# Splitting the Pool engine's third input quad between Pool and DVE for the early chunks, with new handoff semaphores and an extra staging copy into PB

A Trainium2 kernel in raw Bass, reviewed for correctness before it was run.

## The reference

~~~python
import numpy as np
import jax
import jax.numpy as jnp
def _softmax(x, axis=-1):
    return jax.nn.softmax(x, axis=axis)
def _gelu(x):
    return jax.nn.gelu(x, approximate=True)
def _silu(x):
    return jax.nn.silu(x)
def _sigmoid(x):
    return jax.nn.sigmoid(x)
def _layernorm(x, axis=-1, eps=1e-5):
    m = jnp.mean(x, axis=axis, keepdims=True)
    v = jnp.var(x, axis=axis, keepdims=True)
    return (x - m) / jnp.sqrt(v + eps)
def _scatter_add(tgt, idx, src, axis=0):
    return tgt.at[idx].add(src)
def _segment_sum(src, seg, n):
    return jax.ops.segment_sum(src, seg, n)
kernel_name = 'mk_conv_attn_hybrid_d2_conv_nchw96_bdef3e'
def setup_inputs(seed: int = 0):
    np.random.seed(seed)
    _w = jnp.asarray
    def _rec_inputs():
        import jax
        import jax.numpy as jnp
        _gk = jax.random.key(seed)
        x = -0.0005963 + 1.001 * jax.random.normal(jax.random.fold_in(_gk, 1), (8, 96, 64, 64), jnp.float32)
        return x
    x = _rec_inputs()
    def _L0_conv_setup():
        import jax, jax.numpy as jnp
        import numpy as np
        from jax import lax
        DIM = 96
        D_STATE = 16
        D_CONV = 4
        EXPAND = 2
        D_INNER = EXPAND * DIM
        DT_RANK = (DIM + 15) // 16
        EPS = 1e-05
        def _selective_scan(u, delta, A, Bm, Cm, Dp):
            dA = jnp.exp(delta[..., None] * A)
            dBu = delta[..., None] * Bm[:, :, None, :] * u[..., None]
            def step(h, inp):
                dA_t, dBu_t, C_t = inp
                h = dA_t * h + dBu_t
                y = jnp.einsum('ben,bn->be', h, C_t)
                return (h, y)
            h0 = jnp.zeros((u.shape[0], u.shape[2], A.shape[1]), u.dtype)
            _, ys = lax.scan(step, h0, (dA.transpose(1, 0, 2, 3), dBu.transpose(1, 0, 2, 3), Cm.transpose(1, 0, 2)))
            return ys.transpose(1, 0, 2) + u * Dp
        key = jax.random.key(seed)
        ks = jax.random.split(key, 10)
        def nrm(k, shape, scale=0.02):
            return jax.random.normal(k, shape, jnp.float32) * scale
        x = jax.random.normal(ks[0], (8, DIM, 64, 64), jnp.float32)
        in_proj_w = nrm(ks[1], (2 * D_INNER, DIM))
        conv_w = nrm(ks[2], (D_INNER, 1, D_CONV), 0.1)
        conv_b = nrm(ks[3], (D_INNER,), 0.01)
        x_proj_w = nrm(ks[4], (DT_RANK + 2 * D_STATE, D_INNER))
        dt_proj_w = nrm(ks[5], (D_INNER, DT_RANK), 0.1)
        dt_proj_b = jax.random.uniform(ks[6], (D_INNER,), jnp.float32, -5.0, -2.0)
        A_log = jnp.log(jnp.broadcast_to(jnp.arange(1, D_STATE + 1, dtype=jnp.float32), (D_INNER, D_STATE)))
        D = jnp.ones((D_INNER,), jnp.float32)
        out_proj_w = nrm(ks[7], (DIM, D_INNER))
        ln_gamma = jnp.ones((DIM,), jnp.float32)
        ln_beta = jnp.zeros((DIM,), jnp.float32)
        return {'x': x, 'in_proj_w': in_proj_w, 'conv_w': conv_w, 'conv_b': conv_b, 'x_proj_w': x_proj_w, 'dt_proj_w': dt_proj_w, 'dt_proj_b': dt_proj_b, 'A_log': A_log, 'D': D, 'out_proj_w': out_proj_w, 'ln_gamma': ln_gamma, 'ln_beta': ln_beta}
    _L0_conv_all = _L0_conv_setup()
    _L0_conv_in = {k: v for k, v in _L0_conv_all.items() if k in ('in_proj_w', 'conv_w', 'conv_b', 'x_proj_w', 'dt_proj_w', 'dt_proj_b', 'A_log', 'D', 'out_proj_w', 'ln_gamma', 'ln_beta', )}
    del _L0_conv_all
    def _L1_attn_setup():
        import jax, jax.numpy as jnp
        import numpy as np
        N_HEADS = 6
        key = jax.random.key(seed)
        ks = jax.random.split(key, 5)
        B, N, E = (4, 2048, 96)
        scale = 0.02
        return {'x': jax.random.normal(ks[0], (B, N, E), dtype=jnp.float32), 'Wqkv': jax.random.normal(ks[1], (E, 3 * E), dtype=jnp.float32) * scale, 'bqkv': jax.random.normal(ks[2], (3 * E,), dtype=jnp.float32) * scale, 'Wff': jax.random.normal(ks[3], (E, E), dtype=jnp.float32) * scale, 'bff': jax.random.normal(ks[4], (E,), dtype=jnp.float32) * scale}
    _L1_attn_all = _L1_attn_setup()
    _L1_attn_in = {k: v for k, v in _L1_attn_all.items() if k in ('Wqkv', 'bqkv', 'Wff', 'bff', )}
    del _L1_attn_all
    def _L1_ffn_setup():
        import jax, jax.numpy as jnp
        import numpy as np
        def _float_quantize(x, exp_bits, man_bits):
            bias = 2 ** (exp_bits - 1) - 1
            _, e = jnp.frexp(x)
            e = e - 1
            e = jnp.maximum(e, 1 - bias)
            scale = jnp.exp2((e - man_bits).astype(x.dtype))
            q = jnp.round(x / scale) * scale
            max_val = jnp.asarray((2.0 - 2.0 ** (-man_bits)) * 2.0 ** bias, x.dtype)
            q = jnp.where(jnp.abs(q) > max_val, jnp.sign(q) * jnp.inf, q)
            return jnp.where(x == 0, jnp.zeros_like(x), q)
        EXP_MUL, MAN_MUL = (5, 2)
        EXP_ACC, MAN_ACC = (5, 10)
        q_mul = lambda x: _float_quantize(x, EXP_MUL, MAN_MUL)
        q_acc = lambda x: _float_quantize(x, EXP_ACC, MAN_ACC)
        def _qlinear(x, W, b):
            y = q_acc(jnp.einsum('bsk,nk->bsn', q_mul(x), q_mul(W)))
            return q_acc(y + q_mul(b))
        key = jax.random.key(seed)
        ks = jax.random.split(key, 5)
        n_embd, hidden = (96, 4 * 96)
        B, S = (16, 4096)
        s_in = 1.0 / np.sqrt(n_embd)
        s_h = 1.0 / np.sqrt(hidden)
        return {'x': jax.random.normal(ks[0], (B, S, n_embd), jnp.float32), 'W1': jax.random.normal(ks[1], (hidden, n_embd), jnp.float32) * s_in, 'b1': jax.random.normal(ks[2], (hidden,), jnp.float32) * s_in, 'W2': jax.random.normal(ks[3], (n_embd, hidden), jnp.float32) * s_h, 'b2': jax.random.normal(ks[4], (n_embd,), jnp.float32) * s_h}
    _L1_ffn_all = _L1_ffn_setup()
    _L1_ffn_in = {k: v for k, v in _L1_ffn_all.items() if k in ('W1', 'b1', 'W2', 'b2', )}
    del _L1_ffn_all
    return {
        "x": x,
        "L0_conv_in_proj_w": _L0_conv_in["in_proj_w"],
        "L0_conv_conv_w": _L0_conv_in["conv_w"],
        "L0_conv_conv_b": _L0_conv_in["conv_b"],
        "L0_conv_x_proj_w": _L0_conv_in["x_proj_w"],
        "L0_conv_dt_proj_w": _L0_conv_in["dt_proj_w"],
        "L0_conv_dt_proj_b": _L0_conv_in["dt_proj_b"],
        "L0_conv_A_log": _L0_conv_in["A_log"],
        "L0_conv_D": _L0_conv_in["D"],
        "L0_conv_out_proj_w": _L0_conv_in["out_proj_w"],
        "L0_conv_ln_gamma": _L0_conv_in["ln_gamma"],
        "L0_conv_ln_beta": _L0_conv_in["ln_beta"],
        "L1_attn_Wqkv": _L1_attn_in["Wqkv"],
        "L1_attn_bqkv": _L1_attn_in["bqkv"],
        "L1_attn_Wff": _L1_attn_in["Wff"],
        "L1_attn_bff": _L1_attn_in["bff"],
        "L1_ffn_W1": _L1_ffn_in["W1"],
        "L1_ffn_b1": _L1_ffn_in["b1"],
        "L1_ffn_W2": _L1_ffn_in["W2"],
        "L1_ffn_b2": _L1_ffn_in["b2"],
    }
def reference(x, L0_conv_in_proj_w, L0_conv_conv_w, L0_conv_conv_b, L0_conv_x_proj_w, L0_conv_dt_proj_w, L0_conv_dt_proj_b, L0_conv_A_log, L0_conv_D, L0_conv_out_proj_w, L0_conv_ln_gamma, L0_conv_ln_beta, L1_attn_Wqkv, L1_attn_bqkv, L1_attn_Wff, L1_attn_bff, L1_ffn_W1, L1_ffn_b1, L1_ffn_W2, L1_ffn_b2):
    import jax
    import jax.numpy as jnp
    def _L0_conv_ref(x, in_proj_w, conv_w, conv_b, x_proj_w, dt_proj_w, dt_proj_b, A_log, D, out_proj_w, ln_gamma, ln_beta):
        import jax, jax.numpy as jnp
        import numpy as np
        from jax import lax
        DIM = 96
        D_STATE = 16
        D_CONV = 4
        EXPAND = 2
        D_INNER = EXPAND * DIM
        DT_RANK = (DIM + 15) // 16
        EPS = 1e-05
        def _selective_scan(u, delta, A, Bm, Cm, Dp):
            dA = jnp.exp(delta[..., None] * A)
            dBu = delta[..., None] * Bm[:, :, None, :] * u[..., None]
            def step(h, inp):
                dA_t, dBu_t, C_t = inp
                h = dA_t * h + dBu_t
                y = jnp.einsum('ben,bn->be', h, C_t)
                return (h, y)
            h0 = jnp.zeros((u.shape[0], u.shape[2], A.shape[1]), u.dtype)
            _, ys = lax.scan(step, h0, (dA.transpose(1, 0, 2, 3), dBu.transpose(1, 0, 2, 3), Cm.transpose(1, 0, 2)))
            return ys.transpose(1, 0, 2) + u * Dp
        B, C, H, W = x.shape
        L = H * W
        u = x.transpose(0, 2, 3, 1).reshape(B, L, C)
        xz = u @ in_proj_w.T
        xm, z = (xz[..., :D_INNER], xz[..., D_INNER:])
        xc = xm.transpose(0, 2, 1)
        xc = lax.conv_general_dilated(xc, conv_w, window_strides=(1,), padding=[(D_CONV - 1, 0)], dimension_numbers=('NCH', 'OIH', 'NCH'), feature_group_count=D_INNER) + conv_b[None, :, None]
        xm = jax.nn.silu(xc.transpose(0, 2, 1))
        dbl = xm @ x_proj_w.T
        dt = dbl[..., :DT_RANK]
        Bm = dbl[..., DT_RANK:DT_RANK + D_STATE]
        Cm = dbl[..., DT_RANK + D_STATE:]
        delta = jax.nn.softplus(dt @ dt_proj_w.T + dt_proj_b)
        A = -jnp.exp(A_log)
        y = _selective_scan(xm, delta, A, Bm, Cm, D)
        y = y * jax.nn.silu(z)
        out = y @ out_proj_w.T
        mu = out.mean(-1, keepdims=True)
        var = ((out - mu) ** 2).mean(-1, keepdims=True)
        out = (out - mu) * lax.rsqrt(var + EPS) * ln_gamma + ln_beta
        return out.reshape(B, H, W, C).transpose(0, 3, 1, 2)
    def _L1_attn_ref(x, Wqkv, bqkv, Wff, bff):
        import jax, jax.numpy as jnp
        import numpy as np
        N_HEADS = 6
        B, N, E = x.shape
        H = N_HEADS
        D = E // H
        qkv = x @ Wqkv + bqkv
        q, k, v = jnp.split(qkv, 3, axis=-1)
        q = q.reshape(B, N, H, D).transpose(0, 2, 1, 3)
        k = k.reshape(B, N, H, D).transpose(0, 2, 1, 3)
        v = v.reshape(B, N, H, D).transpose(0, 2, 1, 3)
        attn = jnp.einsum('bhnd,bhmd->bhnm', q, k) * D ** (-0.5)
        y = jnp.einsum('bhnm,bhmd->bhnd', attn, v)
        y = y.transpose(0, 2, 1, 3).reshape(B, N, E)
        return y @ Wff + bff
    def _L1_ffn_ref(x, W1, b1, W2, b2):
        import jax, jax.numpy as jnp
        import numpy as np
        def _float_quantize(x, exp_bits, man_bits):
            bias = 2 ** (exp_bits - 1) - 1
            _, e = jnp.frexp(x)
            e = e - 1
            e = jnp.maximum(e, 1 - bias)
            scale = jnp.exp2((e - man_bits).astype(x.dtype))
            q = jnp.round(x / scale) * scale
            max_val = jnp.asarray((2.0 - 2.0 ** (-man_bits)) * 2.0 ** bias, x.dtype)
            q = jnp.where(jnp.abs(q) > max_val, jnp.sign(q) * jnp.inf, q)
            return jnp.where(x == 0, jnp.zeros_like(x), q)
        EXP_MUL, MAN_MUL = (5, 2)
        EXP_ACC, MAN_ACC = (5, 10)
        q_mul = lambda x: _float_quantize(x, EXP_MUL, MAN_MUL)
        q_acc = lambda x: _float_quantize(x, EXP_ACC, MAN_ACC)
        def _qlinear(x, W, b):
            y = q_acc(jnp.einsum('bsk,nk->bsn', q_mul(x), q_mul(W)))
            return q_acc(y + q_mul(b))
        h = jax.nn.relu(_qlinear(x, W1, b1))
        y = _qlinear(h, W2, b2)
        return y
    def _gn(v, G=32, eps=1e-5):
        B_, C_, H_, W_ = v.shape
        g = v.reshape(B_, G, C_ // G, H_, W_)
        m = jnp.mean(g, axis=(2, 3, 4), keepdims=True)
        s = jnp.var(g, axis=(2, 3, 4), keepdims=True)
        return ((g - m) / jnp.sqrt(s + eps)).reshape(v.shape)
    def _ln_c(v, eps=1e-6):
        m = jnp.mean(v, axis=1, keepdims=True)
        s = jnp.var(v, axis=1, keepdims=True)
        return (v - m) / jnp.sqrt(s + eps)
    def _ln_t(v, eps=1e-5):
        m = jnp.mean(v, axis=-1, keepdims=True)
        s = jnp.var(v, axis=-1, keepdims=True)
        return (v - m) / jnp.sqrt(s + eps)
    def _to_tokens(v):
        B_, C_, H_, W_ = v.shape
        return v.reshape(B_, C_, H_ * W_).transpose(0, 2, 1)
    def _from_tokens(t, like):
        B_, C_, H_, W_ = like.shape
        return t.transpose(0, 2, 1).reshape(B_, C_, H_, W_)
    x = x + _L0_conv_ref(_gn(x), L0_conv_in_proj_w, L0_conv_conv_w, L0_conv_conv_b, L0_conv_x_proj_w, L0_conv_dt_proj_w, L0_conv_dt_proj_b, L0_conv_A_log, L0_conv_D, L0_conv_out_proj_w, L0_conv_ln_gamma, L0_conv_ln_beta)
    t = _to_tokens(x)
    t = t + _L1_attn_ref(_ln_t(t), L1_attn_Wqkv, L1_attn_bqkv, L1_attn_Wff, L1_attn_bff)
    t = t + _L1_ffn_ref(_ln_t(t), L1_ffn_W1, L1_ffn_b1, L1_ffn_W2, L1_ffn_b2)
    x = _from_tokens(t, x)
    return x
_drawn_inputs = setup_inputs
def setup_inputs(seed=0):
    import zlib
    import numpy as np
    out = dict(_drawn_inputs(seed))
    spreads = {'L0_conv_D': (1.0, 0.2), 'L0_conv_ln_gamma': (1.0, 0.2), 'L0_conv_ln_beta': (0.0, 0.1)}
    factors = {}
    for name, (base, spread) in spreads.items():
        noise = np.random.default_rng([zlib.crc32(name.encode()), seed]).standard_normal(out[name].shape)
        drawn = base * np.exp(spread * noise) if base else spread * noise
        out[name] = jnp.asarray(drawn.astype(out[name].dtype))
    for name, factor in factors.items():
        out[name] = (out[name] * factor).astype(out[name].dtype)
    return out
~~~

## The kernel before

This version passed the check below.

Parts that the change does not touch are left out, as marked.

~~~python
import numpy as np
import concourse.bass as bass
from concourse import mybir
from contextlib import ExitStack
B, C, L = 8, 96, 4096
INNER, STATE, TAPS, RANK = 192, 16, 4, 6
HEADS, HIDDEN = 6, 384
T = 512
CH = L // T
HALO = TAPS - 1
S = T + 1
LOW = 128
HIGH = INNER - LOW
NSUB = 4
QUADS = 6
QUAD = 4
BLOCKS = QUADS * QUAD
LEAD = 2
ROW = C * L // 128
GT = ROW // CH
FIRST = 3
ZS = 3
XS = 3
LINEAR = 40.0
H = T // 2
W2 = T + H
SPIN = 256
AHEAD = 2
ON = 5
LOWS = {0: (0, 0), 1: (0, 1), 2: (1, 0), 3: (1, 1)}
HIGHS = {4: 0, 5: 1}
BY_DVE = {0: 1, 1: 2, 3: 3}
BY_POOL = {2: 1, 4: 2, 5: 3}
NDBU = 3
NDA = 2
FEED_PE = [("apply", 0), ("up1", 4), ("down", 5), ("var", 2), ("up0", 3), ("up2", 3), ("cen", 1)]
FEED_ACT = [("hc1", 4), ("yc", 5), ("ln", 2), ("rs", 2), ("hc0", 3), ("sq", 1), ("hc2", 3)]
FEED_DVE = [("q8", 3), ("x2", 0), ("hb0", 4), ("hb2", 4), ("hb1", 4), ("h8", 4), ("yb", 5)]
OVER = 1
def build(nc, I, cols, out):
    f32, f16 = mybir.dt.float32, mybir.dt.float16
    fp8 = mybir.dt.float8e5
    ALU = mybir.AluOpType
    ACT = mybir.ActivationFunctionType
    AX = mybir.AxisListType
    ctx = ExitStack()
    with ctx:
        def sb(name, shape, dt=f32):
            return ctx.enter_context(nc.sbuf_tensor(name, shape, dt))
        def bank(name, n=1):
            return ctx.enter_context(nc.psum_tensor(name, [128, T] if n == 1 else [128, n, T], f32))
        def sem(name):
            return ctx.enter_context(nc.semaphore(name))
        LAST = B * CH - 1
# ... lines 55 to 57 left out
            def __add__(self, n):
                return Chunk(self.first, self.batch, self.c + n)
            def __sub__(self, n):
                return Chunk(self.first, self.batch, self.c - n)
        def known(k):
            return isinstance(k, int)
        def batch(k):
            return k // CH if known(k) else k.batch + k.c // CH
        def place(k):
            return (k if known(k) else k.c) % CH
        def there(k):
            return not known(k) or 0 <= k <= LAST
        def early(k):
            return not known(k) or 0 <= k <= LAST - CH
        def inside(k):
            return 0 <= k <= LAST - CH - OVER
        def later(k):
            return not known(k) or CH <= k <= LAST
        def ahead(k):
            return not known(k) or FIRST * CH <= k <= LAST
        def count(k, per, more=0):
            return k * per + more if known(k) else k.first[per] + (k.c * per + more)
        def kept(k):
            return count(k, 16, 16 * (CH + 2) + 16)
        class Progress:
            def __init__(self, name, per=1, exists=there):
                self.sem, self.per, self.exists = sem(name), per, exists
            def at(self, k, n=None):
                return count(k, self.per, LEAD * self.per + (self.per if n is None else n))
        class ByBatch(Progress):
            def at(self, k, n=None):
                return batch(k) * self.per + (LEAD * self.per + (self.per if n is None else n))
        class Ahead(Progress):
            def at(self, k):
                return count(k, 1, LEAD + 1 - FIRST * CH)
        R = sb("R", [128, QUADS, QUAD, S])
        flat = R[:, :, :, :].rearrange("p s q t -> p (s q t)")
# ... lines 95 to 109 left out
        W = pieces(kept_w, cols["kept"])
# ... lines 111 to 146 left out
        D = sb("D", [128, NDBU, QUAD, T + 1])[:, :, :, 0:T]
        bc_d = nc.dram_tensor("bc_d", (2, 2, STATE, T), f32).ap()
        lo_d = nc.dram_tensor("lo_d", (2, 2, 32, QUAD, T), f32).ap()
        hi_d = nc.dram_tensor("hi_d", (2, 2, 32, 2, T), f32).ap()
# ... lines 151 to 157 left out
        G = sb("G", [C + 1, C + 1])
# ... lines 159 to 162 left out
        MT = sb("MT", [C + 1, 2, 2, C])
        x1s = nc.dram_tensor("x1s", (B, C, L), f32).ap()
        ths = nc.dram_tensor("ths", (B, C, L), f32).ap()
# ... lines 166 to 171 left out
        h8 = sb("h8", [128, 3, T], fp8)
        y16 = sb("y16", [C, T], f16)
        DA = [bank(f"DA{n}") for n in range(NDA)]
        Y, PB, G0, G1, G2, G3 = bank("Y"), bank("PB"), bank("G0"), bank("G1"), bank("G2"), bank("G3")
        w_in, w_rest, once_in, cwb_in = sem("w_in"), sem("w_rest"), sem("once_in"), sem("cwb_in")
        w_act, w_dve = sem("w_act"), sem("w_dve")
        w_conv, w_fold, w_ready = sem("w_conv"), sem("w_fold"), sem("w_ready")
        gx_in = [sem("gx_in0"), sem("gx_in1"), sem("gx_in2"), sem("gx_in3")]
        g_stats = sem("g_stats")
        s_in = sem("s_in")
        passed = sem("passed")
        x_in, xq_in = sem("x_in"), sem("xq_in")
        bc_out, sp_out = sem("bc_out"), [sem("dl_out"), sem("du_out")]
        b_in = [sem("b_in0"), sem("b_in1")]
        c_in = [sem("c_in0"), sem("c_in1")]
        d_in = [sem("d_in0"), sem("d_in1")]
        u_in = [sem("u_in0"), sem("u_in1")]
        first_quad = sem("first_quad")
        soft_low, dl_low, du_low = sem("soft_low"), sem("dl_low"), sem("du_low")
        low_out = [sem("dl_low_out"), sem("du_low_out")]
        o_out, x1_out, th_out = sem("o_out"), sem("x1_out"), sem("th_out")
        x1_in, th_in = sem("x1_in"), sem("th_in")
        late_x, late_t = sem("late_x"), sem("late_t")
        normed = Progress("normed")
        gset = ByBatch("gset")
        gn_mean, gn_dev = Ahead("gn_mean"), Ahead("gn_dev")
        gn_aggr, gn_mm, gn_act = ByBatch("gn_aggr"), ByBatch("gn_mm", 2), ByBatch("gn_act", 6, later)
        front_mm = Progress("front_mm", 4)
        front_ev = Progress("front_ev", 4)
        silued = Progress("silued", 2)
        back_mm = Progress("back_mm", 3)
        st_done = Progress("st_done")
        sp_done = Progress("sp_done", 3)
        dl_done, du_done = Progress("dl_done"), Progress("du_done")
        exp_done = Progress("exp_done", BLOCKS)
        b_put = Progress("b_put", 3)
        dbu_d, dbu_p = Progress("dbu_d", 3), Progress("dbu_p", 3)
        scanned = Progress("scanned", BLOCKS)
        hc_done = Progress("hc_done", QUADS)
        summed = Progress("summed", QUADS)
        skipped = Progress("skipped")
        gated = Progress("gated", 2)
        post_mm = Progress("post_mm", 6)
        post_act = Progress("post_act", 5)
        post_ln = Progress("post_ln", 2)
        post_dve = Progress("post_dve", 4)
        fold_mm, fold_ev = ByBatch("fold_mm", 4), ByBatch("fold_ev", 4, early)
        f_apply, last_tokens = sem("f_apply"), sem("last_tokens")
        f_x2, f_cen, f_sq, f_var = (Progress(n, 1, inside) for n in ("f_x2", "f_cen", "f_sq", "f_var"))
        f_ln, f_rs, f_q8 = (Progress(n, 1, inside) for n in ("f_ln", "f_rs", "f_q8"))
        f_up, f_h16, f_hb, f_h8 = (
            Progress("f_up", 3, inside), Progress("f_h16", 3, inside), Progress("f_hb", 3, inside),
            Progress("f_h8", 1, inside))
        f_down, f_y16, f_yb, f_out = (Progress(n, 1, inside) for n in ("f_down", "f_y16", "f_yb", "f_out"))
        by_act = [normed, gset, gn_mean, gn_dev, gn_act, front_ev, silued, st_done, sp_done, b_put, exp_done, post_act,
                  post_ln, f_sq, f_ln, f_rs, f_h16, f_hb, f_h8, f_y16, f_yb]
        by_dve = [gn_aggr, dl_done, dbu_d, scanned, gated, post_dve, f_q8, f_out, fold_ev]
        by_pe = [gn_mm, front_mm, back_mm, summed, skipped, post_mm, fold_mm, f_x2, f_cen, f_var, f_up, f_down]
        by_pool = [du_done, dbu_p, hc_done]
        def credit(eng, sems):
            for s in sems:
                eng.sem_inc(s.sem, LEAD * s.per)
        block = ctx.enter_context(nc.Block())
        def own_wait(eng):
            eng.sem_inc(passed, 1)
        EXP_LN, SILU = "natural_log_exp_and_others", "silu_and_others"
        PERS = (1, 2, 3, 4, 5, 6, 16, BLOCKS, 32)
        def iterations(eng, iteration, begin=-AHEAD, end=LAST + 1 + ON):
            for g in range(begin, end):
                iteration(g)
        def freed(progress, k, n=None):
            if not progress.exists(k):
                return False
            nc.tensor.wait_ge(progress.sem, progress.at(k, n))
            return True
        def steps_to(k, s):
            return 2 if known(k) and k == 0 and s == 3 else 1
        def skewed(ks, steps, order):
            for s in range(len(ks) + max(lag for _, lag in order)):
                for name, lag in order:
                    if 0 <= s - lag < len(ks):
                        steps[name](ks[s - lag])
        LEFT = list(range(LAST + 1 - CH - OVER, LAST + 1))
        LATE_CEN, LATE_VAR, LATE_UP, LATE_APPLY, LATE_DOWN = (G0, G1), G2, (DA[0], DA[1], Y), PB, G3
        def x1_of(m):
            if known(m) and m == LAST:
                return x1[:, :]
            return xt[:, m % XS, :] if early(m) else tx[:, place(m), :]
        def tokens_of(m):
            if known(m) and m == LAST:
                return th[:, :]
            return tn1[:, m % 2, :] if early(m) else tn[:, place(m), :]
        def part(v):
            return slice(0, T) if v == 0 else slice(T, W2)
# ... lines 266 to 269 left out
        def high(buf):
            return buf[:, QUAD:QUADS, :].unsqueeze(1).to_broadcast([128, 2, 2, T])
        def shaped(quad, s):
            return quad if s in LOWS else quad.rearrange("p (w i) t -> p w i t", i=2)
# ... lines 274 to 281 left out
        def _(sp_eng):
# ... lines 283 to 322 left out
            def spill_bc(k):
                sp_eng.wait_ge(st_done.sem, st_done.at(k))
                if there(k - 2):
                    for n in range(2):
                        sp_eng.wait_ge(b_in[n], count(k - 2, 16, 16))
                        sp_eng.wait_ge(c_in[n], count(k - 2, 16, 16))
                sp_eng.dma_start(bc_d[place(k) % 2].rearrange("w n t -> (w n) t"),
                                 st[32:32 + 2 * STATE, :]).then_inc(bc_out, 16)
# ... lines 331 to 334 left out
            def spill(k, w):
                done, src, spread_in = ((dl_done, dl, d_in), (du_done, du, u_in))[w]
                p = place(k) % 2
                sp_eng.wait_ge(done.sem, done.at(k))
                if there(k - 2):
                    for n in range(2):
                        sp_eng.wait_ge(spread_in[n], count(k - 2, 16, 16))
                sp_eng.dma_start(lo_d[p, w].rearrange("e i t -> (e i) t"), src[:, part(0)]).then_inc(sp_out[w], 16)
                spill_high(p, w, src)
            def first_spills():
# ... lines 345 to 347 left out
                for w, done, src in ((0, dl_done, dl), (1, du_done, du)):
                    sp_eng.wait_ge(done.sem, done.at(0))
                    sp_eng.sem_inc(sp_out[w], 16)
                    spill_high(0, w, src)
            def copies(src, n):
                return src.rearrange("e i t -> e (i t)").unsqueeze(1).to_broadcast([32, NSUB, n * T])
            def spread(k, w, n, dst, landed):
# ... lines 355 to 357 left out
                else:
                    sp_eng.wait_ge(sp_out[w], count(k, 48, 48))
                if n == 0:
                    sp_eng.dma_start(dst[:, 0:QUAD, :], copies(lo_d[p, w], QUAD)).then_inc(landed[0], 16)
# ... lines 362 to 366 left out
            def spread_du(k, n):
                if n == 0:
                    sp_eng.wait_ge(dbu_d.sem, dbu_d.at(k - 1))
                sp_eng.wait_ge(dbu_p.sem, dbu_p.at(k - 1, 1 + 2 * n))
                spread(k, 1, n, us, u_in)
# ... lines 372 to 374 left out
            def load_b(k, n):
                sp_eng.wait_ge(bc_out, count(k, 16, 16))
                sp_eng.wait_ge(dbu_d.sem, dbu_d.at(k - 1, 2 + n))
                sp_eng.wait_ge(dbu_p.sem, dbu_p.at(k - 1, 2 + n))
                sp_eng.dma_start(Bs[:, n, :, :].rearrange("p w t -> p (w t)"),
                                 states(place(k) % 2, 0, n)).then_inc(b_in[n], 16)
            def load_c(k, n):
                sp_eng.wait_ge(bc_out, count(k, 16, 16))
                sp_eng.wait_ge(hc_done.sem, hc_done.at(k - 1, 5 + n))
                sp_eng.dma_start(Cs[:, n, :, :].rearrange("p w t -> p (w t)"),
# ... lines 385 to 403 left out
            def load_late():
                sp_eng.wait_ge(summed.sem, summed.at(LAST))
                sp_eng.wait_ge(x1_out, kept(LAST - 1))
                sp_eng.wait_ge(th_out, kept(LAST - 1))
                src = slice(0, (CH - 1) * T)
                sp_eng.dma_start(tx[:, 0:CH - 1, :], x1s[B - 1, :, src].rearrange("c (k t) -> c k t", t=T)).then_inc(late_x, 16)
                sp_eng.dma_start(tn[0:C, 0:CH - 1, :], ths[B - 1, :, src].rearrange("c (k t) -> c k t", t=T))\
                    .then_inc(late_t, 16)
# ... lines 412 to 462 left out
            for m in LEFT[OVER:]:
                sp_eng.wait_ge(f_out.sem, f_out.at(m))
                t = place(m) * T
                sp_eng.dma_start(out[batch(m), :, t:t + T], x1_of(m)).then_inc(o_out, 16)
            sp_eng.wait_ge(o_out, kept(LAST))
        @block.gpsimd
        def _(pool):
            credit(nc.gpsimd, by_pool)
            def first_delta_u():
                pool.wait_ge(dl_low, 1)
                pool.wait_ge(silued.sem, silued.at(0, 1))
                nc.gpsimd.tensor_tensor(du[:, part(0)], dl[:, part(0)], u[:, 0, part(0)], ALU.mult).then_inc(du_low, 1)
                pool.wait_ge(dl_done.sem, dl_done.at(0))
                nc.gpsimd.tensor_tensor(du[:, part(1)], dl[:, part(1)], u[:, 0, part(1)], ALU.mult).then_inc(du_done.sem, 1)
            def delta_u(k):
                if k == 0:
                    return first_delta_u()
                if k == 1:
                    pool.wait_ge(low_out[1], 16)
                pool.wait_ge(dl_done.sem, dl_done.at(k))
                pool.wait_ge(silued.sem, silued.at(k, 1))
                if there(k - 1):
                    pool.wait_ge(sp_out[1], count(k - 1, 48, 48))
                nc.gpsimd.tensor_tensor(du[:, :], dl[:, :], u[:, place(k) % 2, :], ALU.mult)\
                    .then_inc(du_done.sem, 1)
            def inputs(k, s, done=dbu_p.sem):
                pool.wait_ge(scanned.sem, scanned.at(k, QUAD * (s + 1 - NDBU)))
                pool.wait_ge(b_in[pair(s)], count(k, 16, 16))
                pool.wait_ge(u_in[0 if s in LOWS else 1], count(k, 16, 16))
                nc.gpsimd.tensor_tensor(shaped(D[:, s % NDBU, :, :], s), low(us, s) if s in LOWS else high(us),
                                        of_states(Bs, s), ALU.mult).then_inc(done, 1)
            def product(k, s):
                pool.wait_ge(scanned.sem, scanned.at(k, QUAD * (s + 1)))
                pool.wait_ge(c_in[pair(s)], count(k, 16, 16))
                nc.gpsimd.tensor_tensor(shaped(R[:, s, :, 0:T], s), shaped(R[:, s, :, 1:S], s), of_states(Cs, s),
                                        ALU.mult).then_inc(hc_done.sem, 1)
            def iteration(g):
                if there(g - 1):
                    product(g - 1, 5)
                if there(g):
                    if g == 0:
                        inputs(0, 1, first_quad)
                    inputs(g, 2)
                    product(g, 0)
                    inputs(g, 4)
                if there(g + 1):
                    delta_u(g + 1)
                if there(g):
# ... lines 511 to 516 left out
            def late_result(m):
                pool.wait_ge(f_yb.sem, f_yb.at(m))
                pool.wait_ge(f_x2.sem, f_x2.at(m))
                nc.gpsimd.tensor_tensor(x1_of(m), y16[:, :], x1_of(m), ALU.add).then_inc(f_out.sem, 1)
            for m in LEFT:
                late_result(m)
        @block.scalar
        def _(act):
# ... lines 525 to 532 left out
            def chunk_mean(k):
                act.wait_ge(s_in, count(k, 16, 16 - 16 * FIRST * CH))
                if place(k) == 0:
                    act.wait_ge(gn_aggr.sem, gn_aggr.at(k - CH))
                i, j = place(k) // 2, 3 * (place(k) % 2)
                nc.scalar.activation(xg[:, :], xg[:, :], ACT.Identity, scale=1.0 / GT,
# ... lines 539 to 570 left out
            def set_batch(k):
                act.wait_ge(gn_act.sem, gn_act.at(k))
                nc.scalar.copy(cgs[:, 0:1], gsc[:, :])
                nc.scalar.copy(cgs[:, 1:2], gsh[:, :]).then_inc(gset.sem, 1)
                act.wait_ge(gset.sem, gset.at(k))
            def norm(k):
                if place(k) == 0:
                    set_batch(k)
                act.wait_ge(x_in, count(k, 16, 16))
                lo = HALO if place(k) == 0 else 0
                if lo:
# ... lines 582 to 587 left out
            def evac(k, n, src, after):
# ... lines 589 to 595 left out
                else:
                    v = n - 1
                    nc.scalar.copy(raw[:, 1, part(v)], src[:, 0:T - H * v]).then_inc(front_ev.sem, 1)
            def silu_u(k, after=None):
                act.wait_ge(front_ev.sem, front_ev.at(k, after))
# ... lines 601 to 609 left out
            def state_rows(k, src):
                act.wait_ge(back_mm.sem, back_mm.at(k, 1))
                act.wait_ge(back_mm.sem, back_mm.at(k - 1))
                if there(k - 1):
                    act.wait_ge(bc_out, count(k - 1, 16, 16))
                nc.scalar.activation(st[:, :], src[:, :], ACT.Identity, bias=one_row).then_inc(st_done.sem, 1)
            def parts(k, v, src):
                act.wait_ge(back_mm.sem, back_mm.at(k, 2 + v))
                act.wait_ge(du_done.sem, du_done.at(k - 1))
                if there(k - 1):
                    act.wait_ge(sp_out[0], count(k - 1, 48, 48))
                if k == 1:
                    act.wait_ge(low_out[0], 16)
                nc.scalar.activation(dl[:, part(v)], src[:, 0:T - H * v], ACT.Exp).then_inc(sp_done.sem, 1)
            def softplus(k):
                act.wait_ge(sp_done.sem, sp_done.at(k, 2))
                nc.scalar.activation(dl[:, :], dl[:, :], ACT.Ln, bias=1.0).then_inc(sp_done.sem, 1)
            def put_b(k, s):
                if k == 0 and s == 1:
                    return
                h, w = LOWS[s]
                if s == 3 and place(k + 3) == 0 and later(k + 3):
                    act.wait_ge(gn_act.sem, gn_act.at(k + 3, 4))
                act.wait_ge(b_in[h], count(k, 16, 16))
                act.wait_ge(dbu_d.sem, dbu_d.at(k, BY_DVE[s] - steps_to(k, s)))
                nc.scalar.copy(PB[:, :], Bs[:, h, w, :]).then_inc(b_put.sem, steps_to(k, s))
            def decay(k, s, q):
                j = QUAD * s + q
                if q == 0:
                    act.wait_ge(d_in[0 if s in LOWS else 1], count(k, 16, 16))
                act.wait_ge(scanned.sem, scanned.at(k, j + 1 - NDA))
                i = q if s in LOWS else QUAD + q % 2
                nc.scalar.activation(DA[j % NDA][:, :], ds[:, i, :], ACT.Exp,
                                     scale=A[:, j:j + 1]).then_inc(exp_done.sem, 1)
            def square(k, n, src):
                act.wait_ge(post_mm.sem, post_mm.at(k, 1 + 2 * n))
                act.wait_ge(post_mm.sem, post_mm.at(k, 2) if n else post_mm.at(k - 1, 4))
                nc.scalar.activation(sq[:, :], src[0:C, :], ACT.Square).then_inc(post_act.sem, 1)
            def inv_ln(k, n, src):
                act.wait_ge(post_mm.sem, post_mm.at(k, 2 + 2 * n))
                act.wait_ge(post_dve.sem, post_dve.at(k, 1) if n else post_dve.at(k - 1, 3))
                nc.scalar.activation(rs[:, :], src[0:C, :], ACT.Ln, bias=epsn[0:C, :]).then_inc(post_ln.sem, 1)
            def inv_std(k, n):
                act.wait_ge(post_ln.sem, post_ln.at(k, n + 1))
                nc.scalar.activation(rs[:, :], rs[:, :], ACT.Exp, scale=-0.5).then_inc(post_act.sem, 1)
            def token_copy(k, src):
                act.wait_ge(post_mm.sem, post_mm.at(k, 5))
                act.wait_ge(post_mm.sem, post_mm.at(k - 1, 6))
                nc.scalar.copy(tT[:, :, 0:C], src[:, 0:4 * C].rearrange("p (a c) -> p a c", c=C))\
                    .then_inc(post_act.sem, 1)
            def square_x2(m, src):
# ... lines 661 to 670 left out
            def hidden(m, n, src):
                act.wait_ge(f_up.sem, f_up.at(m, n + 1))
                act.wait_ge(f_h8.sem, f_h8.at(m - 1))
                nc.scalar.copy(h16[:, n, :], src[:, :]).then_inc(f_h16.sem, 1)
            def hidden_bias(m, n):
                act.wait_ge(f_h16.sem, f_h16.at(m, n + 1))
# ... lines 677 to 683 left out
            def output(m, src):
                act.wait_ge(f_down.sem, f_down.at(m))
                act.wait_ge(f_out.sem, f_out.at(m - 1))
                nc.scalar.copy(y16[:, :], src[0:C, :]).then_inc(f_y16.sem, 1)
            def output_bias(m):
                act.wait_ge(f_y16.sem, f_y16.at(m))
                nc.scalar.activation(y16[:, :], y16[:, :], ACT.Identity, bias=b2q[:, :]).then_inc(f_yb.sem, 1)
            def iteration(g):
                if there(g):
                    put_b(g, 1)
                    decay(g, 0, 1)
                if there(g + 1) and g > 0:
                    front_evac(g + 1, 3, G1)
                if there(g - 2):
                    inv_std(g - 2, 1)
                if there(g):
                    decay(g, 0, 2)
                    decay(g, 0, 3)
                if there(g + 1) and g > 0:
                    silu(g + 1)
                if there(g):
                    decay(g, 1, 0)
                    decay(g, 1, 1)
                if there(g + 1):
                    state_rows(g + 1, G0)
                if there(g - 2):
                    token_copy(g - 2, G2)
                if place(g + 3) == 0 and later(g + 3):
                    group_square(g + 3, PB, 1)
                if there(g):
                    decay(g, 1, 2)
                if place(g + 3) == 0 and later(g + 3):
                    group_square(g + 3, PB, 2)
                if there(g):
                    decay(g, 1, 3)
                if inside(g - 11):
                    output(g - 11, G1)
                if there(g):
                    decay(g, 2, 0)
                if there(g + 1):
                    parts(g + 1, 0, G3)
                    parts(g + 1, 1, G0)
                if there(g):
                    decay(g, 2, 1)
                if there(g + 1):
                    softplus(g + 1)
                if place(g + 3) == 0 and later(g + 3):
                    group_scale(g + 3, PB, 1)
                if there(g):
                    decay(g, 2, 2)
# ... lines 734 to 832 left out
            def beginning():
# ... lines 834 to 850 left out
                for v in range(2):
                    act.wait_ge(front_mm.sem, front_mm.at(0, 3 + v))
                    nc.scalar.copy(z[:, 0, part(v)], DA[v][:, 0:T - H * v]).then_inc(front_ev.sem, 1)
                norm(1)
                parts(0, 0, G3)
# ... lines 856 to 879 left out
        def _(dve):
# ... lines 881 to 885 left out
            def stats(n, parts):
                per = ROW // T // len(parts)
                if n:
                    dve.wait_ge(gn_aggr.sem, gn_aggr.at(CH * n - CH))
                for c in range(ROW // T):
                    if c % per == 0:
# ... lines 892 to 916 left out
            step(nc.vector.tensor_scalar(w1q[:, :], w1f, 1.0, None, ALU.mult, saturate=False))
            step(nc.vector.tensor_scalar(w2q[:, :, :], w2f, 1.0, None, ALU.mult, saturate=False))
            step(nc.vector.tensor_scalar(b1h[:, :], b1f, 1.0, None, ALU.mult, saturate=False))
            step(nc.vector.tensor_scalar(b2h[:, :], b2f, 1.0, None, ALU.mult, saturate=False))
            step(nc.vector.tensor_copy(b1q[:, :], b1h[:, :]))
            step(nc.vector.tensor_copy(b2q[:, :], b2h[:, :]))
            stats(1, gx_in[2:3])
            dve.wait_ge(w_fold, 1)
            wf = PB[0:C + 1, 0:2 * C].rearrange("p (v c) -> p v c", c=C)
            step(nc.vector.tensor_copy(wfc[:, :, :], wf[0:C]))
            nc.vector.tensor_copy(gp[C:C + 1, :, :], wf[C:C + 1]).then_inc(w_ready, 1)
            dve.wait_ge(w_ready, 1)
            def aggregate(k):
                if known(k) and k < FIRST * CH:
                    return
                dve.wait_ge(gn_dev.sem, gn_dev.at(k + CH - 1))
                dve.wait_ge(gn_act.sem, gn_act.at(k - CH))
                own_wait(nc.vector)
                nc.vector.bn_aggr(mv[:, batch(k) % FIRST, :], bsa[:, :, :]).then_inc(gn_aggr.sem, 1)
            def inputs(k, s):
                dve.wait_ge(scanned.sem, scanned.at(k, QUAD * (s + 1 - NDBU)))
                if k == 0 and s == 1:
                    return
                dve.wait_ge(b_put.sem, b_put.at(k, BY_DVE[s]))
                dve.wait_ge(u_in[0], count(k, 16, 16))
                nc.vector.tensor_tensor(D[:, s % NDBU, :, :], low(us, s),
                                        PB[:, :].unsqueeze(1).to_broadcast([128, QUAD, T]), ALU.mult)\
                    .then_inc(dbu_d.sem, steps_to(k, s))
            def scan(k, s, q):
                j = QUAD * s + q
                dve.wait_ge(exp_done.sem, exp_done.at(k, j + 1))
                if q == 0:
                    if k == 0 and s == 1:
                        dve.wait_ge(first_quad, 1)
                    elif s in BY_DVE:
                        dve.wait_ge(dbu_d.sem, dbu_d.at(k, BY_DVE[s]))
                    else:
                        dve.wait_ge(dbu_p.sem, dbu_p.at(k, BY_POOL[s]))
                    dve.wait_ge(summed.sem, summed.at(k - 1, s + 1))
                before = 0.0 if place(k) == 0 else R[:, s, q, T:S]
                nc.vector.tensor_tensor_scan(R[:, s, q, 1:S], DA[j % NDA][:, :], D[:, s % NDBU, q, :], before,
                                             ALU.mult, ALU.add).then_inc(scanned.sem, 1)
            def delta(k, *src):
                for v in range(2):
                    if v or k:
                        dve.wait_ge(sp_done.sem, sp_done.at(k))
                    else:
                        dve.wait_ge(soft_low, 1)
                    last = nc.vector.scalar_tensor_tensor(out=dl[:, part(v)], in0=dl[:, part(v)],
                                                          scalar=LINEAR, in1=src[v][:, 0:T - H * v], op0=ALU.min, op1=ALU.max)
                    if k == 0 and v == 0:
                        last.then_inc(dl_low, 1)
                last.then_inc(dl_done.sem, 1)
                if known(k) and k == 0:
                    stats(2, gx_in[3:4])
            def gate(k, v):
                dve.wait_ge(summed.sem, summed.at(k, 4 + 2 * v))
                dve.wait_ge(post_mm.sem, post_mm.at(k - 1, 1))
                nc.vector.tensor_tensor(yv[:, part(v)], Y[:, 0:T - H * v], z[:, k % ZS, part(v)], ALU.mult).then_inc(gated.sem, 1)
            def scale_out(k, o):
                dve.wait_ge(post_act.sem, post_act.at(k, 2))
                nc.vector.scalar_tensor_tensor(out=o[0:C, :], in0=o[0:C, :], scalar=gam, in1=rs[:, :],
                                               op0=ALU.mult, op1=ALU.mult).then_inc(post_dve.sem, 1)
            def add_x(k, o):
                dve.wait_ge(post_dve.sem, post_dve.at(k, 1))
                dve.wait_ge(xq_in, count(k, 16, 16))
                nc.vector.scalar_tensor_tensor(out=x1[:, :], in0=o[0:C, :], scalar=bet, in1=xq[:, :],
                                               op0=ALU.add, op1=ALU.add).then_inc(post_dve.sem, 1)
            def token_norm(k, o):
                dve.wait_ge(post_act.sem, post_act.at(k, 4))
                dve.wait_ge(post_mm.sem, post_mm.at(k - 1, 5))
                if there(k - 1):
                    dve.wait_ge(th_out, kept(k - 1))
                nc.vector.tensor_tensor(th[0:C, :], o[0:C, :], rs[:, :], ALU.mult).then_inc(post_dve.sem, 1)
            def gram(k, o):
                dve.wait_ge(post_mm.sem, post_mm.at(k, 6))
# ... lines 993 to 998 left out
            def fold(k, n, o):
# ... lines 1000 to 1003 left out
                elif n == 2:
                    nc.vector.tensor_tensor(gk[:, :], o[0:C, 0:C], mask, ALU.mult).then_inc(fold_ev.sem, 1)
                elif n == 3:
                    nc.vector.tensor_copy(gp[0:C, :, :], both[0:C]).then_inc(fold_ev.sem, 1)
                else:
                    if there(k - CH - 1):
                        dve.wait_ge(f_x2.sem, f_x2.at(k - CH - 1))
                    nc.vector.tensor_copy(MT[:, batch(k) % 2, :, :], both).then_inc(fold_ev.sem, 1)
            def norm_x2(m, o):
                dve.wait_ge(f_rs.sem, f_rs.at(m))
                dve.wait_ge(f_up.sem, f_up.at(m - 1))
                own_wait(nc.vector)
                nc.vector.tensor_tensor(q8[:, :], o[0:C, :], frs[:, :], ALU.mult, saturate=False).then_inc(f_q8.sem, 1)
            def result(m, o):
                dve.wait_ge(f_x2.sem, f_x2.at(m))
                dve.wait_ge(f_yb.sem, f_yb.at(m))
                nc.vector.tensor_tensor(x1_of(m), o[0:C, :], y16[:, :], ALU.add).then_inc(f_out.sem, 1)
            def iteration(g):
                if place(g + 3) == 0 and later(g + 3):
                    aggregate(g + 3)
                if there(g - 1):
# ... lines 1025 to 1027 left out
                    scan(g, 0, 1)
                if there(g - 2):
                    token_norm(g - 2, G0)
                if there(g):
                    scan(g, 0, 2)
                    inputs(g, 1)
                if place(g - 10) == 0 and early(g - 10):
                    fold(g - 10, 4, G1)
                if there(g):
                    scan(g, 0, 3)
                if inside(g - 12):
                    result(g - 12, G2)
                if there(g - 1):
                    gate(g - 1, 1)
                if there(g):
                    scan(g, 1, 0)
                    scan(g, 1, 1)
                    scan(g, 1, 2)
                    scan(g, 1, 3)
                    scan(g, 2, 0)
                if there(g - 2):
                    gram(g - 2, G2)
                if there(g):
                    scan(g, 2, 1)
                if there(g + 1):
                    delta(g + 1, G3, G0)
                if there(g):
                    scan(g, 2, 2)
                    inputs(g, 3)
                    scan(g, 2, 3)
                if there(g - 1):
                    scale_out(g - 1, G1)
                if there(g):
                    scan(g, 3, 0)
                if there(g - 1):
                    add_x(g - 1, G1)
                if there(g):
# ... lines 1065 to 1107 left out
            def last_copy(src):
                dve.wait_ge(post_mm.sem, post_mm.at(LAST, 5))
                dve.wait_ge(post_mm.sem, post_mm.at(LAST - 1, 6))
                nc.vector.tensor_copy(tT[:, :, 0:C], src[:, 0:4 * C].rearrange("p (a c) -> p a c", c=C))\
                    .then_inc(last_tokens, 1)
# ... lines 1113 to 1136 left out
        def _(pe):
# ... lines 1138 to 1245 left out
            def fold(k, n, o):
                both = o[0:C + 1, 0:2 * C].rearrange("p (v c) -> p v c", c=C)
                if n == 1:
                    pe.wait_ge(post_dve.sem, post_dve.at(k + CH - 1))
                else:
                    pe.wait_ge(fold_ev.sem, fold_ev.at(k, n - 1))
# ... lines 1252 to 1298 left out
            def iteration(g):
# ... lines 1300 to 1322 left out
                if place(g + 3) == 0 and later(g + 3):
                    pe.wait_ge(dbu_d.sem, dbu_d.at(g, BY_DVE[1]))
                    group_centre(g + 3, PB)
                if there(g + 1):
# ... lines 1327 to 1446 left out
            def beginning():
# ... lines 1448 to 1455 left out
                dt_proj(0, 1, G0)
                one(PB[0:C + 1, 0:2 * C].rearrange("p (v c) -> p v c", c=C), wfT, idcen).then_inc(w_fold, 1)
                conv(1, 0, G2)
                pe.wait_ge(front_ev.sem, front_ev.at(0))
# ... lines 1460 to 1481 left out
            def late_down(m):
                pe.wait_ge(f_y16.sem, f_y16.at(m - 1))
                down(m, LATE_DOWN)
            pe.wait_ge(fold_ev.sem, fold_ev.at(LAST))
            skewed(LEFT, {"apply": late_apply, "cen": late_centre, "var": late_variance,
                          "up0": lambda m: late_up(m, 0), "up1": lambda m: late_up(m, 1),
                          "up2": lambda m: late_up(m, 2), "down": late_down}, FEED_PE)
def kernel(x, L0_conv_in_proj_w, L0_conv_conv_w, L0_conv_conv_b, L0_conv_x_proj_w, L0_conv_dt_proj_w,
# ... lines 1490 to 1579 left out
    for name, a in laid.items():
        arrays[f"in_{name}"] = np.ascontiguousarray(a)
        aps[name] = nc.dram_tensor(f"in_{name}", a.shape, mybir.dt.from_np(a.dtype), kind="ExternalInput").ap()
    out = nc.dram_tensor("out_0", (B, C, L), mybir.dt.float32, kind="ExternalOutput").ap()
# ... lines 1584 to 1587 left out
~~~

## The change

In the first chunks Pool is the slow engine, so one of the four blocks of quad 2's `D` product moves to DVE in chunks 0 to 9, except chunk 5, where PB is needed for the next batch's group statistics. ACT stages the state row `Bs[:, 1, 0, :]` in PB, DVE forms `D[:, 2, 3, :]` from it, and Pool forms only `D[:, 2, 0:3, :]`. Two new `Progress` semaphores, `block_b` and `block_d`, order the staging copy, the product, the scan that uses it and the next overwrite of PB. `seen(k)` raises each count across chunks that do not share, so the usual `at(k)` thresholds stay valid.

~~~diff
--- before.py
+++ after.py
@@ -72,8 +72,10 @@
         def inside(k):
             return 0 <= k <= LAST - CH - OVER
         def later(k):
             return not known(k) or CH <= k <= LAST
+        def shares(k):
+            return 0 <= k < CH + 2 and not (place(k + 3) == 0 and later(k + 3))
         def ahead(k):
             return not known(k) or FIRST * CH <= k <= LAST
         def count(k, per, more=0):
             return k * per + more if known(k) else k.first[per] + (k.c * per + more)
@@ -186,8 +188,9 @@
         c_in = [sem("c_in0"), sem("c_in1")]
         d_in = [sem("d_in0"), sem("d_in1")]
         u_in = [sem("u_in0"), sem("u_in1")]
         first_quad = sem("first_quad")
+        block_b, block_d = Progress("block_b"), Progress("block_d")
         soft_low, dl_low, du_low = sem("soft_low"), sem("dl_low"), sem("du_low")
         low_out = [sem("dl_low_out"), sem("du_low_out")]
         o_out, x1_out, th_out = sem("o_out"), sem("x1_out"), sem("th_out")
         x1_in, th_in = sem("x1_in"), sem("th_in")
@@ -243,8 +246,13 @@
             if not progress.exists(k):
                 return False
             nc.tensor.wait_ge(progress.sem, progress.at(k, n))
             return True
+        def seen(k):
+            n = 1
+            while k + n <= LAST and not shares(k + n):
+                n += 1
+            return n
         def steps_to(k, s):
             return 2 if known(k) and k == 0 and s == 3 else 1
         def skewed(ks, steps, order):
             for s in range(len(ks) + max(lag for _, lag in order)):
@@ -488,8 +496,12 @@
             def inputs(k, s, done=dbu_p.sem):
                 pool.wait_ge(scanned.sem, scanned.at(k, QUAD * (s + 1 - NDBU)))
                 pool.wait_ge(b_in[pair(s)], count(k, 16, 16))
                 pool.wait_ge(u_in[0 if s in LOWS else 1], count(k, 16, 16))
+                if s == 2 and shares(k):
+                    nc.gpsimd.tensor_tensor(D[:, 2, 0:3, :], us[:, 0:3, :],
+                                            Bs[:, 1, 0, :].unsqueeze(1).to_broadcast([128, 3, T]), ALU.mult).then_inc(done, 1)
+                    return
                 nc.gpsimd.tensor_tensor(shaped(D[:, s % NDBU, :, :], s), low(us, s) if s in LOWS else high(us),
                                         of_states(Bs, s), ALU.mult).then_inc(done, 1)
             def product(k, s):
                 pool.wait_ge(scanned.sem, scanned.at(k, QUAD * (s + 1)))
@@ -630,10 +642,16 @@
                 h, w = LOWS[s]
                 if s == 3 and place(k + 3) == 0 and later(k + 3):
                     act.wait_ge(gn_act.sem, gn_act.at(k + 3, 4))
                 act.wait_ge(b_in[h], count(k, 16, 16))
+                if s == 3 and shares(k):
+                    act.wait_ge(block_d.sem, block_d.at(k))
                 act.wait_ge(dbu_d.sem, dbu_d.at(k, BY_DVE[s] - steps_to(k, s)))
                 nc.scalar.copy(PB[:, :], Bs[:, h, w, :]).then_inc(b_put.sem, steps_to(k, s))
+            def put_block_b(k):
+                act.wait_ge(b_in[1], count(k, 16, 16))
+                act.wait_ge(dbu_d.sem, dbu_d.at(k, BY_DVE[1] - (1 if k == 0 else 0)))
+                nc.scalar.copy(PB[:, :], Bs[:, 1, 0, :]).then_inc(block_b.sem, seen(k))
             def decay(k, s, q):
                 j = QUAD * s + q
                 if q == 0:
                     act.wait_ge(d_in[0 if s in LOWS else 1], count(k, 16, 16))
@@ -703,8 +721,10 @@
                     silu(g + 1)
                 if there(g):
                     decay(g, 1, 0)
                     decay(g, 1, 1)
+                    if shares(g):
+                        put_block_b(g)
                 if there(g + 1):
                     state_rows(g + 1, G0)
                 if there(g - 2):
                     token_copy(g - 2, G2)
@@ -941,8 +961,13 @@
                 dve.wait_ge(u_in[0], count(k, 16, 16))
                 nc.vector.tensor_tensor(D[:, s % NDBU, :, :], low(us, s),
                                         PB[:, :].unsqueeze(1).to_broadcast([128, QUAD, T]), ALU.mult)\
                     .then_inc(dbu_d.sem, steps_to(k, s))
+            def block_inputs(k):
+                dve.wait_ge(scanned.sem, scanned.at(k - 1))
+                dve.wait_ge(block_b.sem, block_b.at(k))
+                dve.wait_ge(u_in[0], count(k, 16, 16))
+                nc.vector.tensor_tensor(D[:, 2, 3, :], us[:, 3, :], PB[:, :], ALU.mult).then_inc(block_d.sem, seen(k))
             def scan(k, s, q):
                 j = QUAD * s + q
                 dve.wait_ge(exp_done.sem, exp_done.at(k, j + 1))
                 if q == 0:
@@ -952,8 +977,10 @@
                         dve.wait_ge(dbu_d.sem, dbu_d.at(k, BY_DVE[s]))
                     else:
                         dve.wait_ge(dbu_p.sem, dbu_p.at(k, BY_POOL[s]))
                     dve.wait_ge(summed.sem, summed.at(k - 1, s + 1))
+                if s == 2 and q == 3 and shares(k):
+                    dve.wait_ge(block_d.sem, block_d.at(k))
                 before = 0.0 if place(k) == 0 else R[:, s, q, T:S]
                 nc.vector.tensor_tensor_scan(R[:, s, q, 1:S], DA[j % NDA][:, :], D[:, s % NDBU, q, :], before,
                                              ALU.mult, ALU.add).then_inc(scanned.sem, 1)
             def delta(k, *src):
@@ -1042,8 +1069,10 @@
                 if there(g):
                     scan(g, 1, 0)
                     scan(g, 1, 1)
                     scan(g, 1, 2)
+                    if shares(g):
+                        block_inputs(g)
                     scan(g, 1, 3)
                     scan(g, 2, 0)
                 if there(g - 2):
                     gram(g - 2, G2)
~~~

## The check

The check is the build for the chip, then a run in the instruction-level simulator with its race detector on. The run must end, and the outputs must be finite and agree with the reference within bounds. The ways it can end:

A. it passes
B. a data race: two accesses to the same memory (SBUF, PSUM or DRAM) that nothing orders, a PSUM bank conflict among them
C. a semaphore race: a wait that different increments can meet, or an increment or clear that is not ordered with a wait and can change what the wait sees
D. deadlock or hang: instructions wait on each other for ever, whether the build finds the cycle, the simulator stops, or the run times out
E. NaN or inf turns up in an output or on the way
F. wrong values: finite, but they differ from the reference by more than the check allows
G. a read of memory that was never written or still holds another tile's data, or an access out of bounds
H. the build refuses the kernel: no space, an operand or instruction that the hardware rules do not allow, or a check of the builder such as low-precision accumulation
I. the chip stops the program with an error

## The review, before the run

**Semaphore counts (greatest risk).** `block_b` and `block_d` are `Progress` objects with `per` 1. Their threshold is `count(k, self.per, LEAD * self.per + ...)`, so with `LEAD = 2`, `at(k)` is k + 3. Every `Progress` count therefore presumes an opening credit of `LEAD * per`.

That credit comes only from `credit(eng, sems)`, over the lists `by_act`, `by_dve`, `by_pe` and `by_pool`. `Progress.__init__` registers nothing. Every older `Progress` object appears in one of the four lists. The change touches none of them, and `block_b` and `block_d` are in none. The omitted lines are unchanged, so they cannot name the new semaphores. Both start at 0 instead of 2.

**Trace of chunk 0.** `shares(0)` holds, because place(3) is not 0. ACT runs `put_block_b(0)` after `decay(0, 1, 1)`. It needs `b_in[1]` and `dbu_d.at(0, 1)`, which is 6 of credit plus the one increment from `inputs(0, 0)`. It then adds `seen(0)` = 1, so `block_b` is 1.

DVE reaches `block_inputs(0)` after `scan(0, 1, 2)` and executes `dve.wait_ge(block_b.sem, block_b.at(k))`, which asks for 3. Two more increments would have to come from `put_block_b(1)` and `put_block_b(2)`, in ACT's iterations 1 and 2.

ACT cannot get there. `decay(0, 2, 1)` has j = 9 and waits for `scanned.at(0, 8)`. The eighth scan is `scan(0, 1, 3)`, which stands behind `block_inputs(0)` in DVE's program order. `put_b(0, 3)` would also wait for `block_d.at(0)` = 3, and only the stuck DVE raises `block_d`. ACT and DVE wait on each other, and Pool, PE and the output DMAs starve behind them.

**`seen` arithmetic.** Sharing chunks are 0–4 and 6–9. Increments are 1, 1, 1, 1, 2, then 1, 1, 1, 55. Totals after chunks 4, 6 and 9 are 6, 7 and 64, which is right relative to a credited base. The missing base of 2 is not made up by chunk 4 or chunk 9, since chunk 0 already blocks.

**PB.** `put_block_b` waits for DVE's last read, in `inputs(k, 1)`, through `BY_DVE[1]`. The `1 if k == 0` correction matches the skipped `inputs(0, 1)`. The next ACT write, `put_b(k, 3)`, waits on `block_d`. PE's `group_centre` uses PB when g + 3 starts a later batch; chunk 5 is excluded and chunk 13 lies past the sharing range. No bank conflict was found by reading.

**D slot 2.** Pool writes rows 0–2 and DVE writes row 3, disjoint. The previous user is quad 5 of chunk k − 1. DVE waits for `scanned.at(k - 1)`, which is all 24 scans, and Pool's wait `scanned.at(k, 0)` is the same value. `scan(k, 2, 3)` waits on `block_d`; rows 0–2 are covered by `dbu_p`.

**Bs and us reuse.** `load_b(k + 1, 1)` waits for the third `dbu_d` step of chunk k, which follows `put_b(k, 3)` and so follows `put_block_b(k)` in ACT order. The load of low `us` rows waits on `dbu_d.at(k)` in `spread_du`, and `inputs(k, 3)` follows `block_inputs(k)` on DVE. Both are safe.

**Shapes and numerics.** `LOWS[2]` is (1, 0), so `Bs[:, 1, 0, :]` is the right state row. The three-row Pool product and the one-row DVE product equal the old four-row one. Only `us` is an SBUF tensor input for DVE; the other input is in PSUM. No uninitialised read is reached before the stop.

The place that deserves the least trust is the declaration `block_b, block_d = Progress("block_b"), Progress("block_d")` beside the unchanged credit lists.

A 2%, B 1%, C 2%, D 92%, E 0%, F 1%, G 0%, H 2%, I 0%.

Forecast: D

## The result

The version deadlocked.

~~~text
DeadlockException: Deadlock detected!
simulate(): machine quiescent with 8 timeline(s) still parked — deadlock:
  core 0 I-116: parked on SemWait { wait: SyncWait { sync_type: semaphore, id: 157, ant_name: Some("dl_done"), wait_mode: sem_ge_imm, wait_value: Some(4), wait_reg: None }, receive_overhead_ns: 0 }
  core 0 I-16450: parked on SemWait { wait: SyncWait { sync_type: semaphore, id: 130, ant_name: Some("block_b"), wait_mode: sem_ge_imm, wait_value: Some(3), wait_reg: None }, receive_overhead_ns: 11 }
  core 0 I-23219: parked on SemWait { wait: SyncWait { sync_type: semaphore, id: 157, ant_name: Some("dl_done"), wait_mode: sem_ge_imm, wait_value: Some(4), wait_reg: None }, receive_overhead_ns: 12 }
  core 0 I-4532: parked on SemWait { wait: SyncWait { sync_type: semaphore, id: 163, ant_name: Some("scanned"), wait_mode: sem_ge_imm, wait_value: Some(56), wait_reg: None }, receive_overhead_ns: 8 }
  core 0 I-6859: parked on SemWait { wait: SyncWait { sync_type: semaphore, id: 163, ant_name: Some("scanned"), wait_mode: sem_ge_imm, wait_value: Some(56), wait_reg: None }, receive_overhead_ns: 8 }
  core 0 I-6861: parked on DeviceAcquire { device: Engine { engine: Activation, component: WAIT_STAGE }, role: OTHER, parts: DeviceParts { mask: 65535, mode: 0 } }
  core 0 I-6863: parked on DeviceAcquire { device: Engine { engine: Activation, component: WAIT_STAGE }, role: OTHER, parts: DeviceParts { mask: 65535, mode: 0 } }
  core 0 I-6865: parked on DeviceAcquire { device: Engine { engine: Activation, component: WAIT_STAGE }, role: OTHER, parts: DeviceParts { mask: 65535, mode: 0 } }
  Core 0: DVE waits for ACT, ACT waits for DVE.
  Core 0: DVE is stuck at I-16450 (EventSemaphore, just before kernel.py:969): block_b (Sem130) is 1 and must be >= 3. ACT I-6936 (TensorCopy, kernel.py:653) would add 1, but comes 46 instructions after I-6859, where ACT is stuck; 7 more instructions would add to it.
  Core 0: ACT is stuck at I-6859 (Activation, kernel.py:660): scanned (Sem163) is 55 and must be >= 56. DVE I-16453 (TensorScalarPtr, kernel.py:984) would add 1, but comes 2 instructions after I-16450, where DVE is stuck; 1528 more instructions would add to it.
  Core 0: SP is stuck at I-116 (DMACopy, kernel.py:350): dl_done (Sem157) is 3 and must be >= 4. DVE I-16463 (TensorScalarPtr, kernel.py:992) would add 1, but comes 7 instructions after I-16450, where DVE is stuck; 62 more instructions would add to it.
[cut]
~~~

## The repair

A later version passed the same check. Against the failing version:

~~~diff
--- before.py
+++ after.py
@@ -220,21 +220,21 @@
         post_dve = Progress("post_dve", 4)
         fold_mm, fold_ev = ByBatch("fold_mm", 4), ByBatch("fold_ev", 4, early)
         f_apply, last_tokens = sem("f_apply"), sem("last_tokens")
         f_x2, f_cen, f_sq, f_var = (Progress(n, 1, inside) for n in ("f_x2", "f_cen", "f_sq", "f_var"))
         f_ln, f_rs, f_q8 = (Progress(n, 1, inside) for n in ("f_ln", "f_rs", "f_q8"))
         f_up, f_h16, f_hb, f_h8 = (
             Progress("f_up", 3, inside), Progress("f_h16", 3, inside), Progress("f_hb", 3, inside),
             Progress("f_h8", 1, inside))
         f_down, f_y16, f_yb, f_out = (Progress(n, 1, inside) for n in ("f_down", "f_y16", "f_yb", "f_out"))
-        by_act = [normed, gset, gn_mean, gn_dev, gn_act, front_ev, silued, st_done, sp_done, b_put, exp_done, post_act,
+        by_act = [block_b, normed, gset, gn_mean, gn_dev, gn_act, front_ev, silued, st_done, sp_done, b_put, exp_done, post_act,
                   post_ln, f_sq, f_ln, f_rs, f_h16, f_hb, f_h8, f_y16, f_yb]
-        by_dve = [gn_aggr, dl_done, dbu_d, scanned, gated, post_dve, f_q8, f_out, fold_ev]
+        by_dve = [block_d, gn_aggr, dl_done, dbu_d, scanned, gated, post_dve, f_q8, f_out, fold_ev]
         by_pe = [gn_mm, front_mm, back_mm, summed, skipped, post_mm, fold_mm, f_x2, f_cen, f_var, f_up, f_down]
         by_pool = [du_done, dbu_p, hc_done]
         def credit(eng, sems):
             for s in sems:
                 eng.sem_inc(s.sem, LEAD * s.per)
         block = ctx.enter_context(nc.Block())
         def own_wait(eng):
             eng.sem_inc(passed, 1)
         EXP_LN, SILU = "natural_log_exp_and_others", "silu_and_others"
~~~

## Why

**The fault.** The change declares `block_b, block_d = Progress("block_b"), Progress("block_d")` and leaves `by_act` and `by_dve` as they were. A `Progress` threshold comes from `count(k, self.per, LEAD * self.per + (self.per if n is None else n))`. With `per` 1 and `LEAD = 2` that is k + 3, so each wait presumes that the semaphore already stands at 2. That 2 is added only by `credit`, which runs `eng.sem_inc(s.sem, LEAD * s.per)` over the lists. The two new semaphores are in no list, so they start at 0.

**The order of events.** On ACT, in code order, `put_block_b(0)` follows `decay(0, 1, 1)`, `decay(0, 2, 1)` comes later in the same iteration, and `put_block_b(1)` comes in iteration 1. On DVE, `scan(0, 1, 2)` comes first, then `block_inputs(0)`, then `scan(0, 1, 3)`.

ACT passes `put_block_b(0)` and adds `seen(0)` = 1. DVE reaches `dve.wait_ge(block_b.sem, block_b.at(k))` with k = 0, which asks for 3. This is the message "block_b (Sem130) is 1 and must be >= 3".

ACT goes on to `decay`, whose wait is `scanned.at(k, j + 1 - NDA)`. `scanned` has a credit of 48 (2 × 24), so the printed 55 means seven scans: four of quad 0 and three of quad 1. The wanted 56 means j + 1 − 2 = 8, so j = 9, which is `decay(0, 2, 1)`. The eighth scan is `scan(0, 1, 3)`, behind DVE's wait. DVE therefore waits for an ACT increment that lies after ACT's wait, and ACT waits for a DVE scan that lies after DVE's wait.

The tool's other counts agree. Nine chunks share (0–4 and 6–9). One has added to `block_b`, the named I-6936 is the next, and "7 more" remain. For `scanned`, 64 × 24 − 7 = 1529, which is the named instruction plus "1528 more".

SP is a consequence. `dl_done` at 3 is its credit of 2 plus `delta(0)`. The wanted 4 comes from `delta(1)`, which DVE would run after `scan(0, 2, 1)`.

**The repair.** It adds `block_b` to `by_act` and `block_d` to `by_dve`, the lists of the engines that raise them. Both then start at 2, and the first increment brings each to 3, exactly `at(0)`. The wait still requires the real staging copy or product, so the repair supplies the missing base and does not loosen any ordering. It cures the fault.

Both entries are needed by the arithmetic. With only `block_b` credited, `block_inputs(0)` would bring `block_d` to 1, and DVE's own `dve.wait_ge(block_d.sem, block_d.at(k))` before `scan(0, 2, 3)` would ask for 3. The next increment, in `block_inputs(1)`, lies behind it on DVE. That variant is not run.

`shares`, `seen`, the three-row Pool product, the copy into PB and the placement of the calls stand unchanged in the shown repair, so they are not the cause. With the credit, `seen` gives the needed totals: 2 + 6 + 1 = 9 = `at(6)`.

**Not settled.** The list is cut and does not name the engines of I-4532 and I-23219. Whether the split saves any time is not shown.

## On a chip

It would hang on a chip as well, because the two waits are real semaphore waits in the instruction streams and no engine can supply the missing two counts. The Trainium skill's page "Debugging Trainium Hangs" names unsatisfiable semaphore waits as a cause of hangs; that this program would hang there follows from the code's arithmetic and was not run.

## The review in hindsight

The review named the fault, the letter and the stuck pair before the run. The deciding step was to ask where the `LEAD` in the threshold is paid: "`Progress.__init__` registers nothing", so only the four lists can give the credit, and neither new object is in one. It then followed chunk 0 to both waits, and the run printed the same numbers: `block_b` 1 against 3, and ACT at the wait for the eighth scan.

One point was left short. For `block_d` the trace of chunk 0 names only one waiter: `put_b(0, 3)` "would also wait for `block_d.at(0)` = 3". The review states under D slot 2 that `scan(k, 2, 3)` waits on `block_d`, but it does not add that this wait too asks for 3 in chunk 0, so the second missing credit would stop DVE ahead of its own later increment even if `block_b` were credited. This did not affect the forecast.

## What to carry to other kernels

When a change adds a semaphore to a scheme whose thresholds include an opening offset, find the line that pays the offset and check that the new semaphore reaches it. Work out the first trip's wait as a number: start value plus the increments that can come before it. Do this for each new semaphore separately, and compare the waiter's place in its engine's order with the place of every increment it needs.
